# A change to a kernel

A Trainium2 kernel in Tile. Each change is traced through the code before it is run; then its result is given, and at the end why.

## The inputs

The reference program's inputs, by name, type and shape:

~~~text
L0_attn_x: float32 [8, 1024, 512]
L0_attn_W1: float32 [512, 3072]
L0_attn_b1: float32 [3072]
L0_attn_W2: float32 [1024, 512]
L0_attn_b2: float32 [512]
L0_attn_init_h: float32 [1024]
L0_ffn_gate_w: float32 [512, 32]
L0_ffn_shared_gate_w: float32 [512, 1024]
L0_ffn_shared_up_w: float32 [512, 1024]
L0_ffn_shared_down_w: float32 [1024, 512]
L0_ffn_routed_gate_w: float32 [32, 512, 1024]
L0_ffn_routed_up_w: float32 [32, 512, 1024]
L0_ffn_routed_down_w: float32 [32, 1024, 512]
~~~

## The kernel

This version passes the check below. Parts that the changes do not touch are left out, as marked.

~~~python
from contextlib import ExitStack
import concourse.bass as bass
import concourse.tile as tile
from concourse import mybir
from concourse.masks import make_identity
from concourse._compat import with_exitstack
FP = mybir.dt.float32
I32 = mybir.dt.int32
AF = mybir.ActivationFunctionType
ALU = mybir.AluOpType
AX = mybir.AxisListType
ET = mybir.EngineType
DRAM = bass.MemoryType.DRAM
PSUM = bass.MemoryType.PSUM
P = 128
T = 512
NT = T // P
BL = 32
NA = P // BL
C = 384
CT = C // P
CO = P
WIDTHS = (
# ... lines 24 to 26 left out
SPLIT_MIN = 236
EPS = 1e-5
# ... lines 29 to 46 left out
):
    nc = tc.nc
    B, S, H = x.shape
    N = B * S
    DI = init_h.shape[0]
    E, _, I = rgate_w.shape
    KH = H // P
    NJ = DI // P
    NI = I // P
    NTILE = N // P
    NCHUNK = N // T
    CPS = S // T
    assert len(WIDTHS) == E and max(WIDTHS) <= C and list(WIDTHS) == sorted(WIDTHS, reverse=True)
    KOV = -(-(N - WIDTHS[-1]) // CO)
    least = [sum(w + 1 for w in WIDTHS[E - m :]) for m in range(1, E + 1)]
    MAXOV = max(m + 1 + (N - n) // CO for m, n in enumerate(least) if n <= N)
    NCOL = E * CT + MAXOV * (CO // P)
    HA = H // NA
    xf = x.rearrange("b s h -> (b s) h")
    of = out.rearrange("b s h -> (b s) h")
    const = ctx.enter_context(tc.tile_pool(name="const", bufs=1))
    dram = ctx.enter_context(tc.tile_pool(name="dram", bufs=1, space=DRAM))
    xnd = dram.tile([N, H], FP, name="xnd")
    rec1 = dram.tile([N + 1, H], FP, name="rec1")
    rec2 = dram.tile([N + 1, 2 * H], FP, name="rec2")
    def work(name):
        if now < SC:
            return pools["work"].tile([P, 512], FP, tag="w", name=name)
        assert now % 7 == 6
        return ps_x.tile([P, 512], FP, tag=f"x{(now // 7 + 1) % 2}", name=name)
    def aligned():
        while now % 7 != 6:
            yield
    pools = {}
    ident = const.tile([P, P], FP, name="ident")
    make_identity(nc, ident)
    ones = const.tile([P, P], FP, name="ones")
    nc.vector.memset(ones, 1.0)
    upper = const.tile([P, P], FP, name="upper")
# ... lines 86 to 90 left out
    def iota(name, n, step, base, cm=0):
        tf = const.tile([P, n], FP, name=name)
        def fill():
            ti = op.tile([P, n], I32, name=name + "_i", tag="T")
            nc.gpsimd.iota(ti, pattern=[[step, n]], base=base, channel_multiplier=cm)
            nc.vector.tensor_copy(tf, ti)
        later.append(fill)
        return tf
    NIO = max(NCOL, P)
# ... lines 100 to 103 left out
    wid = const.tile([P, E], FP, name="wid")
    def widths(first, last):
        for e in range(first, last):
            nc.vector.memset(wid[:, e : e + 1], float(WIDTHS[e]))
    tok = iota("tok", NTILE, P, 0, cm=1)
    mhalf = const.tile([P, NT], FP, name="mhalf")
    nc.vector.memset(mhalf, -0.5)
    gw = const.tile([P, KH, E], FP, name="gw")
    b2b = const.tile([P, H], FP, name="b2b")
    piece = const.tile([P, 1], FP, name="piece")
    carry = const.tile([P, NJ], FP, name="carry")
    rank = const.tile([P, NTILE], FP, name="rank")
    emax = const.tile([P, NTILE], FP, name="emax")
    ovexp = const.tile([P, MAXOV], I32, name="ovexp")
    nov = const.tile([P, 1], I32, name="nov")
    eid = const.tile([P, E], I32, name="eid")
    def expert(where, *more):
        e = nc.values_load(
            where, engines=[ET.SP, *more], min_val=0, max_val=E - 1,
            skip_runtime_bounds_check_because="the numbers of experts, or a count of them, clamped",
        )
        return [w[bass.ds(e, 1)].rearrange("o a b -> (o a) b") for w in (rgate_w, rup_w, rdown_w)]
    class Chunk:
        def __init__(self, alloc, alloc_w, name, cols, fours, width, w_src, whole=False, direct=True, split=False):
            self.whole = whole
            self.direct = direct
            self.split = split
            self.alloc, self.alloc_w, self.name, self.w_src = alloc, alloc_w, name, w_src
            self.rest = []
            self.width, self.cols, self.fours = width, cols, fours
            self.nat, self.sm, self.xs, self.src = [], [], [], None
            self.tiles = [
                (t, min(P, width - t * P)) for t in range(-(-width // P))
            ]
# ... lines 138 to 153 left out
        def weights(self):
            for tag in (0, 1, "d"):
                self.weight(tag)
        def quarter(self, q, a, m):
            w = self.nat[q][:, a].rearrange("p g k (b m f) -> p (g k) b m f", m=2, f=P)
            return w[:, :, :, m, :]
# ... lines 160 to 185 left out
        def gather_in(self):
            for t in range(len(self.tiles)):
                self.gather_tile(t)
        def gather_piece(self, k):
            t, b = divmod(k, NA)
            if b * BL >= (self.tiles[t][1] if t < len(self.tiles) else 0):
                return
            if b == 0:
                self.xs.append(self.alloc([P, NA, HA], "xs", f"{self.name}_xs{t}"))
            nc.gpsimd.indirect_dma_start(
                out=self.xs[t][:, b, :], out_offset=None,
                in_=rec1.rearrange("n (a d) -> (n a) d", a=NA),
                in_offset=bass.IndirectOffsetOnAxis(ap=self.fours(t, b), axis=0),
            )
# ... lines 200 to 218 left out
        def gather_rest(self):
            for t in range(len(self.tiles)):
                self.rest_tile(t)
        def rest_tile(self, t):
            if t >= len(self.tiles):
                return
            n = self.tiles[t][1]
            r = self.alloc([P, 2 * H], "rest", f"{self.name}_rest{t}")
            nc.gpsimd.indirect_dma_start(
                out=r[:n, :], out_offset=None, in_=rec2[:, :],
                in_offset=bass.IndirectOffsetOnAxis(ap=self.cols(t)[:n, :], axis=0),
            )
            self.rest.append(r)
        def pace(self):
            nc.gpsimd.tensor_copy(pin, self.mark)
# ... lines 234 to 256 left out
        def block(self, name, g, k, j):
            q, b = divmod(j, QW // P)
            if name in ("P3", "P6", "P7"):
                n = {"P6": 0, "P7": 1, "P3": 2}[name]
                return self.sm[q][:, n, g * KQ + k, b // 2 * P : (b // 2 + 1) * P]
            a, m = {"P1": (0, 0), "P2": (1, 0), "P5": (0, 1), "P4": (1, 1)}[name]
            return self.nat[q][:, a, g, k, (b + m) * P : (b + m + 1) * P]
        def down(self, j, h):
            W = self.width
            for m in range(KH):
                nc.tensor.matmul(
                    accs[m][:, :W], lhsT=self.wd[:, j, m * P : (m + 1) * P], rhs=h[:, :W],
                    start=(j == 0), stop=(j == NI - 1),
                )
            if j == NI - 1:
                self.evict()
        def evict(self):
            W = self.width
# ... lines 275 to 314 left out
            def two(t):
                return t[:, :W].rearrange("p (g c) -> p g c", g=2)
# ... lines 317 to 321 left out
                def product(n):
                    ps = banks.get(n, chain)
                    new = n in ("P1", "P2", "P5")
                    for g in range(2):
                        for k in range(KQ):
                            nc.tensor.matmul(
                                ps[:, g * w : (g + 1) * w], lhsT=self.block(n, g, k, j),
                                rhs=self.rows[n][:, k, :],
                                start=(new and g == 0 and k == 0), stop=(k == KQ - 1),
                                skip_group_check=True,
                            )
                def snap(tag, ps):
                    o = alloc([P, SPLIT], tag, f"{name}_{tag}{p}")
                    nc.scalar.copy(o[:, :W], ps[:, :W])
                    return two(o)
# ... lines 337 to 372 left out
        def compute(self, pend, between):
            (self.strassen if self.split else self.plain)(pend, between)
        def store(self):
            nb = -(-self.width // BL)
            self.y = ydram[next(yturn) % len(ydram)]
            rows = self.y.rearrange("(b c) (a d) -> a c b d", c=BL, a=NA)
            for a in range(NA):
                nc.sync.dma_start(
                    out=rows[a, :, :nb, :],
                    in_=self.yT[a * BL : (a + 1) * BL, :nb].rearrange("p b m r -> p b (m r)"),
                )
# ... lines 384 to 398 left out
        def silu(self, t):
            if t < len(self.tiles):
                z = self.rest[t][: self.tiles[t][1], H:]
                nc.scalar.activation(z, z, AF.Silu)
# ... lines 403 to 417 left out
    pin = const.tile([1, 1], FP, name="pin")
    accs = []
    ydram = [dram.tile([C, H], FP, name=f"ydram{q}") for q in range(3)]
    yturn = iter(range(E))
    QW = I // 2
    SPLIT = max([w for w in WIDTHS[1:]])
    wd_turn = iter(range(E))
    bank_turn = iter(range(1 << 20))
    def bank(name, n=None):
        n = next(bank_turn) % 4 if n is None else n
        return pools["bank"].tile([P, 512], FP, tag=f"k{n}", name=name)
    def alloc_w(tag, name):
        if tag == "nat":
            return pools["wa"].tile([P, KH * I], FP, tag="nat", name=name, bufs=3)
        n = next(wd_turn) % 2
        return pools["wb" if n else "wa"].tile([P, KH * I], FP, tag=f"wd{n}", name=name)
    def alloc2(shape, tag, name):
        bufs = {
            "xs": 2 * CT, "xsT": 2, "sig": 2, "h": 4, "yT": 1, "rest": 2 * CT,
            "ts": 2, "sm": 2, "top": 2, "low": 1, "s1": 1, "s2": 1, "s5": 1,
        }
        pool = pools["in" if tag in ("xs", "xsT") else "by"]
        return pool.tile(shape, FP, tag=tag, name=name, bufs=bufs[tag])
    chunks = [
        Chunk(
            alloc2, alloc_w, f"e{e}",
            lambda t, e=e: pools["idx"][:, e * CT + t : e * CT + t + 1],
            lambda t, b, e=e: pools["fours"][:, b, e * CT + t : e * CT + t + 1],
            WIDTHS[e], lambda e=e: expert(eid[0:1, e : e + 1], *[ET.Pool, ET.Activation][: 2 * (e == 0)]), e == 0, e == E - 1,
            0 < e and WIDTHS[e] >= SPLIT_MIN,
        )
        for e in range(E)
    ]
    NP = DI // (2 * P)
    JOBS = [
        (int(pair), kind)
        for word in "0fih 1fih 0gu 2fih 1gu 3fih 2gu 3gu".split()
        for pair, kinds in [(word[0], word[1:])] for kind in kinds
    ]
    JC = len(JOBS)
    SC = 7 * JC
    NJOB = NCHUNK * JC
    NPL = 3
    HT = T // 2
    KQ = KH // 2
    cols = {
        "f": (W1, DI), "i": (W1, 2 * DI), "h": (W1, 0), "g": (sgate_w, 0), "u": (sup_w, 0),
    }
    sdram = [dram.tile([P, 4 * KQ * P], FP, name=f"sdram{q}") for q in range(JC)]
    c1 = ExitStack()
    hp = c1.enter_context(tc.tile_pool(name="hp", bufs=1))
    xp = c1.enter_context(tc.tile_pool(name="xp", bufs=5))
    op = c1.enter_context(tc.tile_pool(name="op", bufs=1))
    sm = c1.enter_context(tc.tile_pool(name="sm", bufs=2))
    one = c1.enter_context(tc.tile_pool(name="one", bufs=1))
    ps_u = c1.enter_context(tc.tile_pool(name="ps_u", bufs=1, space=PSUM))
    pools["work"] = c1.enter_context(tc.tile_pool(name="ps_p", bufs=1, space=PSUM))
    order = ExitStack()
    order.enter_context(tc.manual_schedule())
    cj = ExitStack()
    jp = cj.enter_context(tc.tile_pool(name="jp", bufs=2, side="right"))
    ps_b = cj.enter_context(tc.tile_pool(name="ps_b", bufs=3, space=PSUM, side="right"))
    ps_x = cj.enter_context(tc.tile_pool(name="ps_x", bufs=1, space=PSUM, side="right"))
    now = 0
    steps = {}
    def at(slot, what, *args):
        assert slot >= now
        steps.setdefault(slot, []).append(lambda: what(*args))
    xnTs = {}
    class Prep:
        def __init__(self, c):
            self.c = c
            self.xs = {}
        def load(self, t):
            i = self.c * NT + t
            x_t = xp.tile([P, H], FP, tag="x", name=f"x{i}")
            nc.sync.dma_start(out=x_t, in_=xf[i * P : (i + 1) * P, :])
            self.xs[t] = x_t
        def stats(self, t):
            i = self.c * NT + t
            if t == 0:
                self.mv = sm.tile([P, NT, 2], FP, tag="mv", name=f"mv{self.c}")
                self.rs = sm.tile([P, NT], FP, tag="rs", name=f"rs{self.c}")
            st = sm.tile([P, 6], FP, tag="st", name=f"st{i}")
            nc.vector.bn_stats(st, self.xs[t])
            nc.vector.bn_aggr(self.mv[:, t, :], st)
        def variance(self, t, n):
            nc.vector.tensor_scalar(
                self.rs[:, t : t + n], self.mv[:, t : t + n, 1], EPS, None, ALU.add
            )
        def spread(self, t, n):
            rs = self.rs[:, t : t + n]
            nc.gpsimd.tensor_tensor(rs, rs, mhalf[:, :n], ALU.pow)
        def keep(self):
            rows = slice(self.c * T, (self.c + 1) * T)
            nc.sync.dma_start(out=of[rows, :], in_=xf[rows, :])
        def normal(self, t):
            nc.vector.tensor_scalar(
                self.xs[t], self.xs[t], self.mv[:, t, 0:1], self.rs[:, t : t + 1],
                ALU.subtract, ALU.mult,
            )
        def store(self, t):
            i = (self.c * NT + t) * P
            nc.sync.dma_start(out=xnd[i : i + P, :], in_=self.xs[t])
        def pieces(self, t):
            i = (self.c * NT + t) * P
            x = self.xs[t] = xp.tile([P, NA, H // NA], FP, tag="x", name=f"xq{self.c * NT + t}")
            rows = xnd[i : i + P, :].rearrange("(b c) (a d) -> a c b d", c=BL, a=NA)
            for a in range(NA):
                nc.sync.dma_start(out=x[a * BL : (a + 1) * BL, :, :], in_=rows[a])
        def turn(self, t):
            if t == 0:
                xnTs[self.c] = jp.tile([P, KH, T], FP, tag="xnT", name=f"xnT{self.c}")
            nc.vector.transpose(
                xnTs[self.c][:, :, t * P : (t + 1) * P].rearrange("p k (b c) -> p b k c", c=BL),
                self.xs[t].rearrange("p b (r k) -> p b k r", k=KH),
            )
        def again(self, t):
            i = (self.c * NT + t) * P
            self.xs[t] = xp.tile([P, H], FP, tag="x", name=f"xr{self.c * NT + t}")
            nc.sync.dma_start(out=self.xs[t], in_=xnd[i : i + P, :])
        def transpose(self, t):
            if t == 0:
                xnTs[self.c] = jp.tile([P, KH, T], FP, tag="xnT", name=f"xnT{self.c}")
            if t > 1:
                tp = work(f"tp{self.c * NT + t}")
            else:
                tp = ps_x.tile([P, 512], FP, tag=f"x{t}", name=f"tp{t}")
            for k in range(KH):
                nc.tensor.transpose(
                    tp[:, k * P : (k + 1) * P], self.xs[t].rearrange("p (q k) -> p k q", k=KH)[:, k, :], ident
                )
            nc.scalar.copy(
                xnTs[self.c][:, :, t * P : (t + 1) * P],
                tp.rearrange("p (k q) -> p k q", k=KH),
            )
        def router(self):
            lgp = work(f"lgp{self.c}")
            for k in range(KH):
                nc.tensor.matmul(
                    lgp[k * E : (k + 1) * E, :], lhsT=gw[:, k, :], rhs=xnTs[self.c][:, k, :],
                    start=True, stop=True, tile_position=(0, k * E),
                )
            self.lgT = xp.tile([P, T], FP, tag="x", name=f"lgT{self.c}")
            nc.scalar.copy(self.lgT, lgp)
        def logits(self):
            self.ps = work(f"lgt{self.c}")
            for t in range(NT):
                nc.tensor.transpose(
                    self.ps[:, t * P : (t + 1) * P], self.lgT[:, t * P : (t + 1) * P], ident
                )
        def choose(self):
            c = self.c
            lg = self.lgT[:, : NT * E].rearrange("p (t e) -> p t e", t=NT)
            nc.vector.tensor_reduce(
                lg, self.ps.rearrange("p (t k e) -> p t e k", t=NT, k=KH), AX.X, ALU.add
            )
            self.top = top = sm.tile([P, NT], FP, tag="top", name=f"top{c}")
            nc.vector.tensor_reduce(top, lg, AX.X, ALU.max)
            oh = sm.tile([P, NT, E], FP, tag="oh", name=f"oh{c}")
            nc.vector.tensor_tensor(
                oh, lg, top.unsqueeze(2).to_broadcast([P, NT, E]), ALU.is_equal
            )
            nc.vector.tensor_tensor(
                oh, oh, desc.unsqueeze(1).to_broadcast([P, NT, E]), ALU.mult
            )
            nc.vector.tensor_reduce(emax[:, c * NT : (c + 1) * NT], oh, AX.X, ALU.max)
        def score(self):
            self.sc = sm.tile([P, NT], FP, tag="sc", name=f"sc{self.c}")
            nc.scalar.activation(self.sc, self.top, AF.Sigmoid)
        def scale(self, t):
            i = self.c * NT + t
            xn = self.xs.pop(t)
            nc.vector.tensor_scalar(xn, xn, self.sc[:, t : t + 1], None, ALU.mult)
            at(now + 6, lambda: nc.sync.dma_start(out=rec1[i * P : (i + 1) * P, :], in_=xn))
        def plan(self, g):
            g += 50 if self.c == 1 else 0
            for t in range(NT):
                at(g + 2 + 2 * t, self.load, t)
                at(g + 16 + 2 * t, self.stats, t)
                at(g + 32 + 2 * t, self.normal, t)
                at(g + 35 + 2 * t, self.store, t)
                at(g + 43 + 2 * t, self.pieces, t)
                at(g + 50 + 2 * t, self.turn, t)
                late = 70 if self.c == NCHUNK - 1 else 0
                at(g + 72 + late + 2 * t, self.again, t)
                at(g + 86 + late + t, self.scale, t)
            at(g + 12, self.keep)
            at(g + 24, self.variance, 0, NT)
            at(g + 28, self.spread, 0, NT)
            at(g + 69, self.router)
            at(g + 76, self.logits)
            at(g + 76, self.choose)
            at(g + 80, self.score)
    first = Prep(0)
    natural = {}
    def load(n):
        p, kind = JOBS[n % JC]
        src, base = cols[kind]
        base += p * 2 * P
        w = natural[n] = jp.tile([P, KH, 2 * P], FP, tag="nat", name=f"nat{n}", bufs=4)
        nc.sync.dma_start(
            out=w, in_=src[:, base : base + 2 * P].rearrange("(p k) f -> p k f", p=P)
        )
    for t in range(NT):
        first.load(t)
        if t % 2:
            load(t // 2)
    vrow = op.tile([4 * NJ, P], FP, tag="s1", name="vrow")
    nc.sync.dma_start(out=vrow[0 : 3 * NJ, :], in_=b1.rearrange("(c p) -> c p", p=P))
    nc.sync.dma_start(out=vrow[3 * NJ :, :], in_=init_h.rearrange("(c p) -> c p", p=P))
    load(2)
    nc.sync.dma_start(out=gw, in_=gate_w.rearrange("(p k) e -> p k e", p=P))
    def zero_rows():
        for a in range(NA):
            nc.vector.memset(piece[a * BL : (a + 1) * BL, :], float(a))
        nc.sync.dma_start(out=b2b, in_=b2.unsqueeze(0).to_broadcast([P, H]))
        zrow = op.tile([1, H], FP, tag="R", name="zrow", bufs=2)
        nc.vector.memset(zrow, 0.0)
        nc.gpsimd.dma_start(out=rec1[N : N + 1, :], in_=zrow)
        for q in range(2):
            nc.gpsimd.dma_start(out=rec2[N : N + 1, q * H : (q + 1) * H], in_=zrow)
    at(30, zero_rows)
    at(4, later[0])
    for k, fill in enumerate(later[1:]):
        at(36 + 4 * k, fill)
    for k in range(4):
        at(60 + 3 * k, widths, k * E // 4, (k + 1) * E // 4)
    def blocks(n):
        w = natural[n]
        return [w[:, k : k + KQ, m : m + P] for m in (0, P) for k in (0, KQ)]
    sums = {}
    def sum_tile(n):
        sums[n] = jp.tile([P, 4, KQ, P], FP, tag="sums", name=f"sums{n}", bufs=3)
    def combine(n, q):
        if q == 0:
            sum_tile(n)
        s = sums[n]
        A11, A12, A21, A22 = blocks(n)
        if q == 0:
            nc.gpsimd.tensor_tensor(s[:, 0], A21, A22, ALU.add)
        elif q == 1:
            nc.gpsimd.tensor_tensor(s[:, 1], s[:, 0], A11, ALU.subtract)
        elif q == 3:
            nc.gpsimd.tensor_tensor(s[:, 3], A12, s[:, 1], ALU.subtract)
        else:
            nc.vector.tensor_tensor(s[:, 2], A11, A21, ALU.subtract)
    def save(n):
        nc.sync.dma_start(
            out=sdram[n % JC][:, :], in_=sums[n].rearrange("p s k f -> p (s k f)")
        )
    def fetch(n):
        sum_tile(n)
        nc.sync.dma_start(
            out=sums[n].rearrange("p s k f -> p (s k f)"), in_=sdram[n % JC][:, :]
        )
    for n in range(NJOB):
        if n >= 3:
            at(7 * (n - 2) + 2, load, n)
        if n >= JC:
            at(7 * (n - 2) + 4, fetch, n)
        else:
            for q, s in ((0, 1), (1, 2), (2, 3), (3, 4)):
                at(7 * max(n - 1, 0) + s, combine, n, q)
            at(max(7 * n + 7, 13), save, n)
    tsum = {}
    def t_sum(c, q):
        b = xnTs[c]
        B11, B12, B21, B22 = (
            b[:, k : k + KQ, m : m + HT] for k in (0, KQ) for m in (0, HT)
        )
        o = jp.tile([P, KQ, HT], FP, tag=f"t{q}", name=f"t{q}_{c}", bufs=1)
        l, r = {
            1: lambda: (B12, B11), 2: lambda: (B22, tsum[c, 1]),
            3: lambda: (B22, B12), 4: lambda: (B21, tsum[c, 2]),
        }[q]()
        nc.vector.tensor_tensor(o, l, r, ALU.subtract)
        tsum[c, q] = o
    for q in range(1, 5):
        at(5 + 3 * q, t_sum, 0, q)
    for c in range(1, NCHUNK):
        for q, s in ((1, -5), (2, -2), (3, 3), (4, 8)):
            at(SC * c + s, t_sum, c, q)
    outs, banks = {}, {}
    def out_of(n):
        c, q = divmod(n, JC)
        p, kind = JOBS[q]
        outs[n] = jp.tile([P, 2, T], FP, tag="out", name=f"{kind}{c}_{p}", bufs=7)
        return outs[n]
    def bias(n, block):
        p, kind = JOBS[n % JC]
        col = "hfi".index(kind) * NJ + 2 * p + block
        return vec[:, col : col + 1]
    def plain(n, s):
        kind = JOBS[n % JC][1]
        for m in (s, s + 1) if s == 6 else (s,):
            block, k = divmod(m, KH)
            if k == 0 and n:
                banks[n, block] = ps_b.tile([P, 512], FP, tag="b", name=f"b{block}_{n}")
            ps = banks[n, block]
            part = slice(0 if n else HT, T)
            nc.tensor.matmul(
                ps[:, part], lhsT=natural[n][:, k, block * P : (block + 1) * P],
                rhs=xnTs[0][:, k, part], start=(k == 0), stop=(k == KH - 1),
            )
            if k == KH - 1:
                o = outs[n] if block else out_of(n)
                if kind in "gu":
                    nc.scalar.copy(o[:, block, :], ps)
                else:
                    nc.scalar.activation(o[:, block, :], ps, AF.Identity, bias=bias(n, block))
    def first_half():
        for block in range(2):
            ps = banks[0, block] = ps_b.tile([P, 512], FP, tag="b", name=f"b{block}_0")
            for k in range(KH):
                nc.tensor.matmul(
                    ps[:, :HT], lhsT=natural[0][:, k, block * P : (block + 1) * P],
                    rhs=xnTs[0][:, k, :HT], start=(k == 0), stop=(k == KH - 1),
                )
    def multiply(name, n):
        c = n // JC
        kind = JOBS[n % JC][1]
        A11, A12, A21, A22 = blocks(n)
        S = sums.get(n)
        b = xnTs[c]
        def B(k, m):
            return b[:, k * KQ : (k + 1) * KQ, m * HT : (m + 1) * HT]
        lhs, rhs, bank = {
            "P1": lambda: (A11, B(0, 0), "b"),
            "P2": lambda: (A12, B(1, 0), "a"),
            "P3": lambda: (S[:, 3], B(1, 1), "c"),
            "P4": lambda: (A22, tsum[c, 4], "b"),
            "P5": lambda: (S[:, 0], tsum[c, 1], "c"),
            "P6": lambda: (S[:, 1], tsum[c, 2], "b"),
            "P7": lambda: (S[:, 2], tsum[c, 3], "b"),
        }[name]()
        new = name in ("P1", "P2", "P5")
        if new:
            if bank == "b":
                ps = ps_b.tile([P, 512], FP, tag="b", name=f"b{n}")
            else:
                if n >= JC:
                    tag = f"x{(n + (bank == 'a')) % 2}"
                else:
                    tag = "x0" if bank == "a" else ("u0", "u1", "x1")[n % 3]
                if tag[0] == "u":
                    ps = ps_u.tile([P, 2, HC], FP, tag=tag, name=f"{bank}{n}")
                    ps = ps.rearrange("p q f -> p (q f)")
                else:
                    ps = ps_x.tile([P, 512], FP, tag=tag, name=f"{bank}{n}")
            banks[n, bank] = ps
        ps = banks[n, bank][:, :HT]
        for k in range(KQ):
            nc.tensor.matmul(
                ps, lhsT=lhs[:, k, :], rhs=rhs[:, k, :],
                start=(new and k == 0), stop=(k == KQ - 1),
                skip_group_check=True,
            )
        def part(tag, bufs):
            o = jp.tile([P, HT], FP, tag=tag, name=f"{tag}{n}", bufs=bufs)
            outs[n, tag] = o
            return o
        def evict(o, block):
            if block is None or kind in "gu":
                nc.scalar.copy(o, ps)
            else:
                nc.scalar.activation(o, ps, AF.Identity, bias=bias(n, block))
        if name == "P1":
            out_of(n)
            evict(part("p1", 2), 0)
            return
        o = outs[n]
        def join(eng, out, *tags):
            l, r = (outs.pop((n, tag)) for tag in tags)
            at(now + 1, lambda: eng.tensor_tensor(out, l, r, ALU.add))
        if name == "P2":
            evict(part("a", 1), None)
            join(nc.vector, o[:, 0, :HT], "a", "p1")
        elif name == "P5":
            evict(part("p5", 2), None)
        elif name == "P6":
            evict(part("u2", 2), 0)
        elif name == "P3":
            evict(part("c", 2), None)
            join(nc.vector, o[:, 0, HT:], "c", "u2")
        elif name == "P7":
            evict(part("u3", 1), 1)
            join(nc.gpsimd if c else nc.vector, o[:, 1, HT:], "u3", "p5")
        elif name == "P4":
            evict(o[:, 1, :HT], 1)
            natural.pop(n)
    ORDER = (("P1", 0), ("P4", 2), ("P5", 0), ("P7", 1), ("P2", 0), ("P6", 0), ("P3", 0))
    rnn_h, ffn_h = {}, {}
    class Cell:
        def __init__(self, c, p):
            self.c, self.p = c, p
        def tmp(self, tag):
            return jp.tile([P, 2, T], FP, tag=tag, name=f"{tag}{self.c}_{self.p}", bufs=1)
        def size(self, v, tag):
            n = JC * self.c + JOBS.index((self.p, "f"))
            self.f, self.i, self.h = (outs[n + q] for q in range(3))
            t = self.tmp(tag)
            setattr(self, "l" + v, t)
            nc.scalar.activation(t, getattr(self, v), AF.Abs)
        def exp(self, v):
            v = getattr(self, v)
            nc.scalar.activation(v, v, AF.Exp, scale=-1.0)
        def log(self, v):
            v = getattr(self, v)
            nc.scalar.activation(v, v, AF.Ln, bias=ones[:, 0:1])
        def difference(self):
            self.d = d = self.lf
            nc.vector.tensor_tensor(d, d, self.li, ALU.subtract)
        def less(self):
            d = self.d
            nc.vector.scalar_tensor_tensor(d, self.i, 0.0, d, ALU.min, ALU.add)
        def more(self):
            d = self.d
            nc.vector.scalar_tensor_tensor(d, self.f, 0.0, d, ALU.min, ALU.subtract)
        def gate(self, v, sign):
            nc.scalar.activation(getattr(self, v), self.d, AF.Sigmoid, scale=sign)
        def sigmoid(self):
            self.e = self.tmp("m")
            nc.scalar.activation(self.e, self.h, AF.Sigmoid)
        def positive(self):
            nc.scalar.activation(self.h, self.h, AF.Relu)
        def value(self):
            nc.vector.scalar_tensor_tensor(self.h, self.e, 0.5, self.h, ALU.min, ALU.add)
        def weighed(self):
            nc.vector.tensor_tensor(self.f, self.f, self.h, ALU.mult)
        def scan(self, s):
            c, p = self.c, self.p
            j = 2 * p + s
            if s == 0:
                rnn_h[c, p] = hp.tile([P, 2, T], FP, tag="r", name=f"h{c}_{p}", bufs=4)
            h = rnn_h[c, p]
            start = ginit if c % CPS == 0 else carry
            nc.vector.tensor_tensor_scan(
                h[:, s, :], self.i[:, s, :], self.f[:, s, :], start[:, j : j + 1],
                ALU.mult, ALU.add,
            )
            if (c + 1) % CPS:
                nc.vector.tensor_copy(carry[:, j : j + 1], h[:, s, T - 1 : T])
        def plan(self):
            g = SC * self.c + 7 * JOBS.index((self.p, "f"))
            n = self.c > 0
            for slots, what, *args in (
                ((24, 24), self.size, "f", "d"), ((26, 25), self.exp, "lf"),
                ((27, 26), self.size, "i", "m"), ((29, 28), self.exp, "li"),
                ((31, 29), self.log, "lf"), ((33, 31), self.log, "li"),
                ((36, 34), self.difference), ((38, 36), self.less), ((40, 38), self.more),
                ((37, 42), self.sigmoid), ((39, 43), self.positive), ((41, 45), self.value),
                ((43, 40), self.gate, "i", 1.0), ((44, 41), self.gate, "f", -1.0),
                ((46, 46), self.weighed), ((48, 48), self.scan, 0), ((50, 50), self.scan, 1),
            ):
                at(g + slots[n], what, *args)
    class Hidden:
        def __init__(self, c, p):
            self.c, self.p = c, p
            self.n = JC * c + JOBS.index((p, "g"))
        def sigmoid(self):
            self.sig = jp.tile([P, 2, T], FP, tag="m", name=f"ssig{self.c}_{self.p}", bufs=1)
            nc.scalar.activation(self.sig, outs[self.n], AF.Sigmoid)
        def silu(self):
            nc.vector.tensor_tensor(self.sig, self.sig, outs[self.n], ALU.mult)
        def up(self):
            h = hp.tile([P, 2, T], FP, tag="s", name=f"sh{self.c}_{self.p}", bufs=6)
            nc.vector.tensor_tensor(h, self.sig, outs[self.n + 1], ALU.mult)
            ffn_h[self.c, self.p] = h
        def plan(self):
            g = 7 * self.n
            at(g + 25, self.sigmoid)
            at(g + 28, self.silu)
            at(g + 30, self.up)
    for c in range(NCHUNK):
        if c + 1 < NCHUNK:
            Prep(c + 1).plan(SC * c)
        for p in range(NP):
            Cell(c, p).plan()
            Hidden(c, p).plan()
    HC = H // 2
    HQ = HC // 2
    UNIT = ("P1", "P2", "P4", "P6", "P5", "P3", "P7")
    INNER = ("P1", "P2", "P5", "P6", "P3", "P7", "P4")
    tdram = {}
    def out_block(half, k, m):
        w = (W2, sdown_w)[half].rearrange("(q k p) f -> p q k f", k=2, p=P)
        if half:
            w = w.rearrange("p q k (m a r) -> p q k a m r", m=KH, a=2)
            return w[:, :, k, m]
        return w[:, :, k, m * HC : (m + 1) * HC]
    def out_tile(name):
        return op.tile([P, NP, HC], FP, tag="wo", name=name, bufs=3)
    out_blks = {}
    def out_load(half, k, m):
        tag, bufs = (("r", 4), ("s", 6))[half]
        w = hp.tile([P, NP, HC], FP, tag=tag, name=f"wo{half}_{k}{m}", bufs=bufs)
        blk = out_block(half, k, m)
        if half:
            for q in range(NP):
                nc.sync.dma_start(
                    out=w[:, q, :].rearrange("p (m f) -> p m f", m=KH), in_=blk[:, q]
                )
            if (k, m) != (0, 1):
                d = tdram[half, k, m] = dram.tile([P, NP * HC], FP, name=f"bdram{k}{m}")
                at(now + 9, lambda: nc.sync.dma_start(out=d[:, :], in_=w.rearrange("p q f -> p (q f)")))
        else:
            nc.sync.dma_start(out=w, in_=blk)
        out_blks.setdefault(half, []).append(w)
    def out_sum(half, q):
        B11, B12, B21, B22 = out_blks[half][:4]
        l, r = {
            1: lambda: (B12, B11), 3: lambda: (B22, B12),
            2: lambda: (B22, out_blks[half][4]), 4: lambda: (B21, out_blks[half][5]),
        }[q]()
        o = out_tile(f"ot{half}_{q}")
        nc.vector.tensor_tensor(o, l, r, ALU.subtract)
        if q in (1, 2):
            out_blks[half].append(o)
        d = tdram[half, q] = dram.tile([P, NP * HC], FP, name=f"tdram{half}_{q}")
        at(now + 9, lambda: nc.sync.dma_start(out=d[:, :], in_=o.rearrange("p q f -> p (q f)")))
    for half, a in enumerate((6, 14)):
        for k in range(4):
            at(a + 2 * k, out_load, half, *divmod(k, 2))
        for k, q in enumerate((1, 2, 4, 3)):
            at((18, 23, 28, 33, 78, 89, 100, 110)[4 * half + k], out_sum, half, q)
    units = [(c, half) for c in range(NCHUNK) for half in range(2)]
    ALL = [(c, half, name) for c, half in units for name in UNIT]
    def deep(b):
        return 0 < ALL[b][0] < NCHUNK - 2
    LAST = max(b for b in range(len(ALL)) if deep(b))
    inner_of = {}
    for b in range(len(ALL)):
        if deep(b):
            for i, name in enumerate(INNER):
                inner_of[7 * b + 3 * i] = (b, name)
    out_w, out_s, tdram2 = {}, {}, {}
    FAR = 3
    far_turn = iter(range(2 * len(ALL)))
    def out_order():
        piece = []
        for b, u in enumerate(ALL):
            if deep(b):
                piece += [(7 * b + k) for k in range(7)]
                if b == LAST:
                    piece += [7 * b + k for k in range(7, 19)]
                continue
            yield from groups(piece)
            piece = []
            yield ("whole", b)
            if u[0] == 0:
                yield ("made", b)
        yield from groups(piece)
    def groups(piece):
        piece = [s for s in piece if s in inner_of]
        for k in range(0, len(piece), 4):
            yield ("pieces", piece[k : k + 4])
    out_next = out_order()
    def out_fetch():
        kind, what = next(out_next, (None, None))
        if kind is None:
            return
        if "far" in pools and next(far_turn) % (FAR + 3) < FAR:
            o = pools["far"].tile([P, NP, HC], FP, tag="far", name=f"far{now}_{len(out_w)}")
        else:
            o = out_tile(f"w_{kind}_{what if kind != 'pieces' else what[0]}")
        if kind == "pieces":
            o = o.rearrange("p q f -> p (q f)").rearrange("p (s f) -> p s f", s=4)
            for k, step in enumerate(what):
                b, name = inner_of[step]
                out_w[step] = o[:, k, :].rearrange("p (q f) -> p q f", q=2)
                nc.sync.dma_start(
                    out=o[:, k, :], in_=tdram2[ALL[b][1:]][:, INNER.index(name), :]
                )
            return
        out_w[kind, what] = o
        if kind == "made":
            return
        c, half, name = ALL[what]
        if name in ("P1", "P2", "P3"):
            k, m = {"P1": (0, 0), "P2": (1, 0), "P3": (1, 1)}[name]
            if half:
                nc.sync.dma_start(out=o.rearrange("p q f -> p (q f)"), in_=tdram[half, k, m][:, :])
            else:
                nc.sync.dma_start(out=o, in_=out_block(half, k, m))
        else:
            q = {"P5": 1, "P6": 2, "P7": 3, "P4": 4}[name]
            nc.sync.dma_start(out=o.rearrange("p q f -> p (q f)"), in_=tdram[half, q][:, :])
    def quarter(w, half, k, n):
        w = w[:, 2 * k : 2 * k + 2, :]
        if half:
            return w.rearrange("p q (m a r) -> p q a m r", m=KH, a=2)[:, :, n]
        return w[:, :, n * HQ : (n + 1) * HQ].rearrange("p q (m r) -> p q m r", m=KH)
    def out_make(b):
        _, half, name = ALL[b]
        w, made = out_w["whole", b], out_w["made", b]
        t = made.rearrange("p q f -> p (q f)").rearrange(
            "p (s q m r) -> p s q m r", s=4, q=2, m=KH
        )
        B11, B12, B21, B22 = (quarter(w, half, k, n) for k in range(2) for n in range(2))
        for o, l, r in (
            (t[:, 0], B12, B11), (t[:, 1], B22, t[:, 0]), (t[:, 3], B21, t[:, 1]),
            (t[:, 2], B22, B12),
        ):
            nc.vector.tensor_tensor(o, l, r, ALU.subtract)
            yield
    def out_kept(b):
        _, half, name = ALL[b]
        w, made = out_w["whole", b], out_w.pop(("made", b))
        d = tdram2[half, name] = dram.tile([P, 7, 2 * HQ], FP, name=f"d2_{half}_{name}")
        made = made.rearrange("p q f -> p (q f)").rearrange("p (s f) -> p s f", s=4)
        for k, i in enumerate(("P5", "P6", "P7", "P4")):
            nc.sync.dma_start(out=d[:, INNER.index(i), :], in_=made[:, k, :])
    def out_raw(b):
        _, half, name = ALL[b]
        w = out_w["whole", b]
        for i, (k, n) in (("P1", (0, 0)), ("P2", (1, 0)), ("P3", (1, 1))):
            r = jp.tile([P, 2, KH, BL], FP, tag=f"i{i[1]}", name=f"raw{b}{i}", bufs=1)
            nc.scalar.copy(r, quarter(w, half, k, n))
            at(now + 2, lambda r=r, i=i: nc.sync.dma_start(
                out=tdram2[half, name][:, INNER.index(i), :], in_=r.rearrange("p q m r -> p (q m r)"),
            ))
            yield
    HALF = 2 * P
    def out_part(c, half, p):
        h = (rnn_h, ffn_h)[half][c, p]
        return [h[:, k, m * HALF : (m + 1) * HALF] for m in range(2) for k in range(2)]
    def out_combine(c, half, q, p):
        u = (c, half)
        if p == 0:
            out_s[u, q] = op.tile([P, NP, HALF], FP, tag=f"s{q}", name=f"s{q}_{c}_{half}")
        A11, A12, A21, A22 = out_part(c, half, p)
        o = out_s[u, q][:, p, :]
        eng, l, r, op_ = {
            1: lambda: (nc.gpsimd, A21, A22, ALU.add),
            2: lambda: (nc.vector, out_s[u, 1][:, p, :], A11, ALU.subtract),
            3: lambda: (nc.gpsimd, A11, A21, ALU.subtract),
            4: lambda: (nc.vector, A12, out_s[u, 2][:, p, :], ALU.subtract),
        }[q]()
        eng.tensor_tensor(o, l, r, op_)
    for c in range(NCHUNK):
        g = SC * (c + 1)
        fast = c == NCHUNK - 1
        for p in range(NP):
            for q in range(1, 5):
                ends = p == NP - 1
                slot = {
                    1: 3 if ends else 134 + p - SC, 2: 6 if ends else 137 + p - SC,
                    4: 8 + p, 3: 13 + p // 2 if fast else 18 + p,
                }[q]
                at(g + slot, out_combine, c, 0, q, p)
                if fast:
                    slot = (24, 26, 31, 28)[q - 1] + p // 2
                else:
                    slot = (68, 78, 80, 86)[q - 1] + 2 * p
                at(g + slot, out_combine, c, 1, q, p)
    def out_store(b, m, n):
        c, half, _ = ALL[b]
        i = (c * NT + 2 * m) * P
        rows = rec2[i : i + 2 * P, half * H + n * HC : half * H + (n + 1) * HC]
        nc.sync.dma_start(out=rows.rearrange("(q p) f -> p q f", p=P), in_=out_o[c, half, m, n])
    RAW = {"P1": 0, "P2": 1, "P4": 3}
    SUM = {"P5": 1, "P6": 2, "P7": 3, "P3": 4}
    QUAD = {"P2": (0, 0), "P3": (0, 1), "P4": (1, 0), "P5": (1, 1)}
    out_o, out_r, out_bank, inner = {}, {}, {}, {}
    def target(b):
        c, half, name = ALL[b]
        if name in ("P1", "P6", "P7"):
            if b not in out_r:
                tag = "R" if name == "P1" else "T"
                out_r[b] = op.tile([P, 2, HC], FP, tag=tag, name=f"{tag}{b}", bufs=1 + (tag == "R"))
            return out_r[b]
        m, n = QUAD[name]
        if (c, half, m, n) not in out_o:
            out_o[c, half, m, n] = op.tile(
                [P, 2, HC], FP, tag=f"o{m}{n}", name=f"o{half}_{c}_{m}{n}"
            )
        return out_o[c, half, m, n]
    def out_copy(b, o, ps, first, n, reps=None):
        c, half, name = ALL[b]
        if half or name not in ("P2", "P4", "P5"):
            nc.scalar.copy(o, ps)
            return
        first += HC * (name == "P5")
        bias = b2b[:, first : first + n]
        if reps:
            bias = bias.unsqueeze(1).to_broadcast([P, reps, n])
        nc.vector.tensor_tensor(o, ps, bias, ALU.add)
    def out_bank_of(b):
        n = b % 3
        if n == 2:
            return pools["work"].tile([P, 512], FP, tag="w", name=f"u{b}")
        return ps_u.tile([P, 2, HC], FP, tag=f"u{n}", name=f"u{b}").rearrange("p q f -> p (q f)")
    def out_add(b):
        c, half, name = ALL[b]
        R = out_r[b - b % 7]
        def add(o, t):
            nc.vector.tensor_tensor(o, o, t, ALU.add)
        def o(m, n):
            return out_o[c, half, m, n]
# ... lines 1118 to 1131 left out
    def inner_block(b, m, k):
        c, half, name = ALL[b]
        part = slice(m * P, (m + 1) * P)
        if name in RAW:
            return [out_part(c, half, 2 * k + q)[RAW[name]][:, part] for q in range(2)]
        return [out_s[(c, half), SUM[name]][:, 2 * k : 2 * k + 2, part]]
    def inner_sum(b, q):
        o = inner[b, q] = jp.tile([P, 2, P], FP, tag=f"i{q}", name=f"i{q}_{b}", bufs=1)
# ... lines 1140 to 1142 left out
        def made(q):
            t = inner[b, q]
            return [t[:, i, :] for i in range(2)] if n == 2 else [t]
# ... lines 1146 to 1151 left out
    def inner_lhs(b, name):
        if name in RAW:
            m, k = divmod(RAW[name], 2)
            blocks = inner_block(b, m, k)
            return blocks if len(blocks) == 2 else [blocks[0][:, i, :] for i in range(2)]
        return [inner[b, SUM[name]][:, i, :] for i in range(2)]
    def inner_product(step):
# ... lines 1159 to 1178 left out
        else:
            e = inner[b, name] = jp.tile(
# ... lines 1181 to 1186 left out
        def step(s):
            if s in inner_of:
                inner_product(s)
                used[0] += 1
                if used[0] % 4 == 0 or s == left[-1]:
                    out_fetch()
        for b, (c, half, name) in enumerate(ALL):
# ... lines 1194 to 1241 left out
    class Dispatch:
        G = 16
        def big(self, shape, name):
            return xp.tile(shape, FP, tag="x", name=name)
        def bc(self, ap, n):
            return ap.unsqueeze(2).to_broadcast([P, ap.shape[1], n])
        def rep(self, ap, n):
            return ap.unsqueeze(1).to_broadcast([P, n, ap.shape[1]])
        run = None
        oos = []
        def ranks(self, q):
            G = self.G
# ... lines 1254 to 1270 left out
            self.run = sm.tile([P, E], FP, name=f"run{q}", tag="run")
# ... lines 1272 to 1298 left out
        def places(self):
            one, ps = self.one, self.totals
            def col(name):
                return one.tile([E, 1], FP, name=name)
            def row(name, n=E):
                return one.tile([E, n], FP, name=name)
            def total(of, name):
                c = col(name)
                nc.vector.tensor_reduce(c, of, AX.X, ALU.add)
                return c
# ... lines 1309 to 1354 left out
            self.where = where = one.tile([P, E], FP, name="where")
# ... lines 1356 to 1372 left out
        def slots(self):
            one, G = self.one, self.G
            where = one.tile([P, NTILE], FP, name="wheres")
# ... lines 1376 to 1385 left out
            def integer(name, src, *by):
                i = one.tile([P, NTILE], I32, name=name + "_i", tag="int", bufs=2)
                nc.vector.tensor_scalar(i, src, *by)
                f = one.tile([P, NTILE], FP, name=name, tag="as" + name)
                nc.vector.tensor_copy(f, i)
                return f
            yield
            both = one.tile([P, NTILE], I32, name="both")
# ... lines 1394 to 1413 left out
            slot = one.tile([P, NTILE], I32, name="slot")
# ... lines 1415 to 1420 left out
            self.cell = one.tile([P, NTILE], I32, name="cell")
            nc.vector.tensor_copy(self.cell, col)
            yield
        NTAB = 8
        def clear(self):
            self.tabs = [
                dram.tile([P * NCOL, 1], FP, name=f"tab{k}") for k in range(self.NTAB)
            ]
            empty = self.big([P, NCOL], "empty")
            nc.vector.memset(empty, float(N))
            for tab in self.tabs:
                nc.sync.dma_start(out=tab.rearrange("(p c) o -> p (c o)", p=P), in_=empty)
        def enter(self, i):
            nc.gpsimd.indirect_dma_start(
                out=self.tabs[i % self.NTAB][:, :],
                out_offset=bass.IndirectOffsetOnAxis(ap=self.cell[:, i : i + 1], axis=0),
                in_=tok[:, i : i + 1], in_offset=None,
            )
        def collect(self):
            n = self.NTAB // 2
            self.two = [self.big([P, 2, NCOL], f"two{k}") for k in range(n)]
            for k, tab in enumerate(self.tabs):
                nc.sync.dma_start(
                    out=self.two[k // 2][:, k % 2, :],
                    in_=tab.rearrange("(p c) o -> p (c o)", p=P),
                )
        def merge(self, which):
            two = self.two
            if which < 2:
                nc.vector.tensor_tensor(two[which], two[which], two[which + 2], ALU.min)
            elif which == 2:
                nc.vector.tensor_tensor(two[0], two[0], two[1], ALU.min)
            else:
                nc.vector.tensor_tensor(two[0][:, 0, :], two[0][:, 0, :], two[0][:, 1, :], ALU.min)
        def ids(self):
            nc.vector.tensor_copy(pools["idx"], self.two[0][:, 0, :])
        def folds(self):
            self.fold = self.big([P, NA, P], "fold")
            nc.vector.tensor_copy(
                self.fold.rearrange("p b (a c) -> p b a c", c=BL),
                ident.rearrange("p (b c) -> p b c", c=BL).unsqueeze(2).to_broadcast([P, NA, NA, BL]),
            )
        def numbers(self, half):
            ps = bank(f"number{half}")
            f = ps[:, : 2 * NCOL].rearrange("p (b q) -> p b q", b=2)
            for b in range(2):
                nc.tensor.matmul(
                    f[:, b, :], lhsT=self.fold[:, 2 * half + b, :],
                    rhs=self.two[0][:, 0, :], start=True, stop=True, skip_group_check=True,
                )
            nc.vector.tensor_scalar(
                pools["fours"][:, 2 * half : 2 * half + 2, :], f, float(NA), piece[:, 0:1],
                ALU.mult, ALU.add,
            )
# ... lines 1475 to 1487 left out
    vec = const.tile([P, 4 * NJ], FP, name="vec")
# ... lines 1489 to 1491 left out
    ginit = const.tile([P, NJ], FP, name="ginit")
    ge = const.tile([P, NJ], FP, name="ge")
# ... lines 1494 to 1499 left out
    at(8, first.keep)
    at(5, first.router)
    at(8, first.logits)
    at(11, first.choose)
# ... lines 1504 to 1508 left out
    GC = d.G // NT
    def spread_out(gen):
        if next(gen, gen) is not gen:
            at(now + 1, spread_out, gen)
# ... lines 1513 to 1530 left out
        for half in range(2):
# ... lines 1532 to 1534 left out
    PER = [7 * 7 if deep(7 * u) else 7 * 2 * NP for u in range(len(units))]
    PER[LAST // 7 + 1] += len([s for s in inner_of if s >= 7 * LAST + 7])
    TOTAL = sum(PER)
    END = SC * NCHUNK + 18
    RATE = 7 / 3
    filled = 0
    def due(slot):
        c, s = divmod(slot, SC)
        if c == 0:
            return 0
        s -= 1
        before, (a, b) = sum(PER[: 2 * (c - 1)]), PER[2 * (c - 1) : 2 * c]
        if c == NCHUNK:
            return int(before + min(max(RATE * s, 0), a + b))
        return int(before + min(max(s / 62, 0), 1) * a + min(max((s - 62) / 74, 0), 1) * b)
# ... lines 1550 to 1567 left out
    ix = ctx.enter_context(tc.tile_pool(name="ix", bufs=1, side="right"))
    pools["idx"] = ix.tile([P, NCOL], I32, name="idx")
    pools["fours"] = ix.tile([P, NA, NCOL], I32, name="fours")
    c2 = ExitStack()
    pools["wa"] = c2.enter_context(
        tc.tile_pool(name="wa", bufs=1, side="right", reuse_waits="tile")
    )
    pools["in"] = c2.enter_context(
        tc.tile_pool(name="in2", bufs=2, side="right", reuse_waits="tile")
    )
    ps_w = ctx.enter_context(
        tc.tile_pool(name="ps_w", bufs=1, space=PSUM, side="right", reuse_waits="tile")
    )
    pools["bank"] = ps_w
    pools["far"] = c1.enter_context(tc.tile_pool(name="far", bufs=FAR, side="right"))
# ... lines 1583 to 1604 left out
    pools["acc"] = ctx.enter_context(
        tc.tile_pool(name="ps_acc", bufs=4, space=PSUM, reuse_waits="tile")
    )
    for m in range(KH):
        acc = pools["acc"].tile([P, H], FP, tag="acc", name=f"acc{m}")
        nc.vector.memset(acc, 0.0)
        accs.append(acc)
    with ExitStack() as c3:
        pools["wb"] = c3.enter_context(tc.tile_pool(name="wb", bufs=1, reuse_waits="tile"))
        pools["by"] = c3.enter_context(tc.tile_pool(name="by", bufs=2, reuse_waits="tile"))
# ... lines 1615 to 1673 left out
    with tc.tile_pool(name="wo", bufs=3) as wo, tc.tile_pool(name="so", bufs=3) as so:
# ... lines 1675 to 1678 left out
        with tc.For_i(0, n, 1) as i:
            ci = so.tile([P, 1], I32, tag="ci", name="ci")
            nc.vector.tensor_copy(ci, pools["idx"][:, bass.ds(i + E * CT, 1)])
            cf = so.tile([P, NA, 1], I32, tag="cf", name="cf")
            nc.vector.tensor_copy(cf, pools["fours"][:, :, bass.ds(i + E * CT, 1)])
            def alloc(shape, tag, name):
                return so.tile(shape, FP, tag=tag, name=name)
            chunk = Chunk(
                alloc, lambda tag, name: wo.tile([P, KH * I], FP, tag="w", name=name), "ov",
# ... lines 1688 to 1703 left out
_INS = [
# ... lines 1705 to 1708 left out
_OUTS = [((8, 1024, 512), "float32")]
def kernel(**inputs):
# ... lines 1711 to 1717 left out
    for name in _INS:
        a = _np.ascontiguousarray(inputs[name])
        arrays[f"in_{name}_dram"] = a
        args.append(nc.dram_tensor(f"in_{name}_dram", a.shape, _mybir.dt.from_np(a.dtype), kind="ExternalInput").ap())
    for i, (shape, dtype) in enumerate(_OUTS):
        dt = _mybir.dt.from_np(_np.dtype(dtype))
        args.append(nc.dram_tensor(f"out_{i}_dram", shape, dt, kind="ExternalOutput").ap())
# ... lines 1725 to 1730 left out
~~~

## The check

Each version is built for the chip and then run in the instruction-level simulator with its race detector on. The run must end, and the outputs must be finite and agree with the reference within bounds. A version can fail by a data race, a semaphore race, a deadlock, NaN or inf, wrong values, a read of memory that it has not written, or a refusal by the build. The simulator fills memory that was never written with NaN and refuses most reads of bytes that still belong to an earlier tile. Tile gives a tile its slot at its first write; tiles of one tag take their slots in the order in which the code first writes them, while other ready work may be reordered; a deadlock over slots is found when the kernel is built.

## Change 1, to the kernel above

~~~diff
--- before.py
+++ after.py
@@ -591,7 +591,7 @@
             nc.vector.tensor_scalar(xn, xn, self.sc[:, t : t + 1], None, ALU.mult)
             at(now + 6, lambda: nc.sync.dma_start(out=rec1[i * P : (i + 1) * P, :], in_=xn))
         def plan(self, g):
-            g += 50 if self.c == 1 else 0
+            g += 62 if self.c == 1 else 0
             for t in range(NT):
                 at(g + 2 + 2 * t, self.load, t)
                 at(g + 16 + 2 * t, self.stats, t)
@@ -940,7 +940,7 @@
         for k in range(4):
             at(a + 2 * k, out_load, half, *divmod(k, 2))
         for k, q in enumerate((1, 2, 4, 3)):
-            at((18, 23, 28, 33, 78, 89, 100, 110)[4 * half + k], out_sum, half, q)
+            at((18, 23, 28, 33, 78, 86, 94, 116)[4 * half + k], out_sum, half, q)
     units = [(c, half) for c in range(NCHUNK) for half in range(2)]
     ALL = [(c, half, name) for c, half in units for name in UNIT]
     def deep(b):
~~~

### Trace

1. Hunks.
 - Hunk 1: in `Prep.plan`, the offset for `self.c == 1` goes from 50 to 62. This moves every step of chunk 1: tag "x" of `xp` (bufs=5), the `sm` tags, `xnT`, the PSUM tag "w", and the DMAs on `nc.sync`.
 - Hunk 2: half 1 of `out_sum` moves from 78, 89, 100, 110 to 78, 86, 94, 116. It touches `op` tag "wo" (bufs=3), the `hp` tag "s" blocks, and the delayed stores to `tdram`.

2. Constants. `JOBS` holds 3+3+2+3+2+3+2+2 = 20 entries, so JC = 20 and SC = 140. N = 8·1024 = 8192, T = 512, NCHUNK = 16. `Prep(c + 1).plan(SC * c)` gives chunk 1 g = 0, now 62, and chunk 2 g = 140.

3. New slots of chunk 1:
 - load 64, 66, 68, 70; stats 78..84; variance 86; spread 90
 - normal 94..100; store 97..103; pieces 105..111; turn 112..118
 - router 131; logits and choose 138; score 142
 - again 134, 136, 138, 140; scale 148, 149, 150, 151
 - the rec1 stores, from `at(now + 6, ...)`, 154, 155, 156, 157.

4. Does the router still get a legal PSUM tile? `work` tests `now < SC`; 131 and 138 are both below 140, so "w" is used and the assert on `now % 7` is not reached. `choose` is registered after `logits`, so it reads a written tile.

5. Is xnTs[1] complete before use? The last `turn` is at 118, and `t_sum` for c = 1 starts at 140 − 5 = 135. That order holds, with 17 slots between. The score at 142 also precedes the scale at 148.

6. Hunk 2, data. `out_sum` q=1 at 78 makes ot1_1, and q=2 at 86 reads it as `out_blks[half][4]`. Then q=4 at 94 reads ot1_2 as entry 5, and q=3 at 116 reads B22 and B12. Each operand exists by its read. The stores fall at 87, 95, 103 and 125.

7. Hunk 2, slots. The fourth "wo" tile at 116 follows ot1_1's store at 87. For tag "s", four blocks plus sh0 at 72 and sh1 at 107 fill six buffers. The next `up` (JOBS index 16) is at 7·16+30 = 142, after the last read of B22 and B12 at 116. The printed part shows no blocked slot. Any early `out_fetch` in left-out lines cannot be judged.

8. Tag "x" early in chunk 1. The four loaded tiles are last read by stores at 97..103, before pieces at 105. The four pieces are last read by `turn` at 112..118. lgT1 at 131 therefore finds room. Then xr4, xr5, xr6 and xr7 come at 134, 136, 138 and 140, and all five buffers hold lgT1 and xr4..xr7. lgT1 is last used by `choose` at 138.

9. Chunk 2 loads x8, x9, x10 and x11 at 142, 144, 146 and 148. x8 takes lgT1's buffer. Where does x9 at 144 go? x8 has just been loaded and is needed until its store at 140+35 = 175. xr4 is last read by its rec1 store at 154, and xr5..xr7 later still. No buffer of the five is free at 144.

10. Before the change, the scales were at 136..139 and the rec1 stores at 142..145. x9 at 144 then followed the stores of xr4 at 142 and xr5 at 143, so its wait pointed backwards. For a middle chunk, g = 140·c gives again at g+72..78 and stores at g+92..95, before the next loads at g+142. The last chunk has `late = 70`, but no further Prep follows it.

11. Now the wait points forwards. x9's load is `nc.sync.dma_start(out=x_t, ...)`, and it must wait until xr4's rec1 store has completed. That store is also an `nc.sync.dma_start`, issued ten slots later. The Trainium skill's "DMA: Bandwidth & Descriptors" states that semaphore waits for a DMA happen on the issuing sequencer before dispatch. With the written order kept, SP stops at x9 and never issues xr4's store.

12. Could reordering rescue it? The scale and store of xr4 do not depend on x9, so a free scheduler could move them ahead. But `order.enter_context(tc.manual_schedule())` encloses these steps, and `at` fixes their places in written order. Where that context closes is not printed; its name and the slot arithmetic point to kept order.

13. Weighing. Hunk 2 closes on its printed lines. Hunk 1 leaves six live "x" tiles for five buffers at slot 144, with the release behind the waiting load on the same queue. The forecast is a slot deadlock found at the build. The remaining doubt is whether the builder reorders the queue.

Verdict before the run: it deadlocks (chance of passing: 7 in 100).

### Result

The version deadlocked.

~~~text
DeadlockException: Deadlock detected!
Tile x9_1404 (needed by I-1405, InstDMACopy from kernel.py::494) is waiting for a slot of tag 'x' of pool 'xp' (bufs=5); all of that tag's slots are held by x8_1385, xr4_1292, xr5_1312, xr6_1334, xr7_1365.
Tile raw1P1_1556 (needed by I-1557, InstTensorCopy from kernel.py::1036) is waiting for a slot of tag 'i1' of pool 'jp' (bufs=1); all of that tag's slots are held by raw0P1_1454.
If the tiles on a line above must be live at the same time, raise bufs= for their tag or give some of them another tag.
  line 1725, in kernel: with _tile.TileContext(nc) as tc:
~~~

## Trying a fix

Steps 9 and 11 found it: `x9` lacks a tag "x" slot while `x8` and `xr4` to `xr7` hold all five. `raw1P1` likely follows, `raw0P1`'s store being stuck on SP. The repair tried here places chunk 1's `again` and rec1 stores where five buffers suffice.

~~~diff
--- before.py
+++ after.py
@@ -600,5 +600,5 @@
                 at(g + 43 + 2 * t, self.pieces, t)
                 at(g + 50 + 2 * t, self.turn, t)
-                late = 70 if self.c == NCHUNK - 1 else 0
+                late = {1: 56, NCHUNK - 1: 70}.get(self.c, 0)
                 at(g + 72 + late + 2 * t, self.again, t)
                 at(g + 86 + late + t, self.scale, t)
~~~

Chunk 1 reloads at 190 to 196, scales at 204 to 207 and stores at 210 to 213. Chunk 2's `turn` frees a piece before each later reload; `lgT2` at 209 takes the fifth buffer, and `xr8` at 212 follows `xr4`'s store at 210. Both moved hunks stay. The sixth-tile overlap disappears. Unprinted uses of tag "x" around slot 200, perhaps for chunk 0, remain the main risk; success is likely. Chance of passing: 86 in 100.

The patched version passed the check.

The run confirms that with `late` at 56 for chunk 1 both lines of the message go; the patched version was not run on a chip. The patch cures the fault for the check. It gives up the early reload: the rec1 stores move from 154..157 to 210..213, and chunk 1's tiles take the spare "x" buffer during chunk 2. Unprinted uses of that tag were a guess. An offset of 51 would likely serve too. No run tested hunk 2 alone.

## Why change 1 failed

The deciding rule is Tile's slot rule, given under "The check" and shown by the message: a tile gets its slot at its first write and, where all slots of its tag are held, waits until one of the holders is released. In a table of slots whose order is kept, likely by `manual_schedule()`, that release has to be written before the load that needs it where both are issued on the same queue, as here on `nc.sync`. Before the change the offset of 50 protected these lines, because the first two rec1 stores of chunk 1 stood ahead of chunk 2's second load.

On a chip. The build stops while the instructions are being ordered, so no program exists and nothing reaches a chip.

The trace in hindsight. The forecast was right. Step 9 decides it: its five holders at 144 are those the message prints. Step 12 rested on a guess, because the close of `manual_schedule()` is not printed; the deadlock is consistent with kept order. Step 7 left early `out_fetch` calls open. The patched version keeps the hunk 2 timings 86, 94 and 116, so the check does not fail on them there. The trace did not foresee the `raw1P1` line, which is gone in the patched version though no line of that tag was touched; that fits a follow-on of the first wait.

To carry over. When one chunk's steps are shifted in a hand-written slot table, list the live tiles of each shared tag at every first write on that tag that the shift can affect, such as the next chunk's loads and reloads, and check that the release of each reused slot is written before the first write that waits for it.
